# A change to a kernel

A Trainium2 kernel in Tile for eight cores. Each change is traced through the code before it is run; then its result is given, and at the end why.

## The inputs

From the reference program:

~~~python
kernel_name = 'mk_macaron_d1_jaxref_r8_b209a5'
~~~

The reference program's inputs, by name, type and shape, before any split over the cores:

~~~text
L0_attn_hidden_states: bfloat16 [4, 256, 256]
L0_attn_Wq: bfloat16 [256, 256]
L0_attn_Wk: bfloat16 [256, 256]
L0_attn_Wv: bfloat16 [256, 256]
L0_attn_Wo: bfloat16 [256, 256]
L0_attn_learnable_bias: bfloat16 [32, 128]
L0_attn_softmax_offset: bfloat16 [32]
L0_ffn_gate_w: bfloat16 [64, 256]
L0_ffn_w_gate: bfloat16 [64, 256, 176]
L0_ffn_w_up: bfloat16 [64, 256, 176]
L0_ffn_w_down: bfloat16 [64, 176, 256]
L0_ffn_sw_gate: bfloat16 [256, 352]
L0_ffn_sw_up: bfloat16 [256, 352]
L0_ffn_sw_down: bfloat16 [352, 256]
~~~

## The kernel

This version passes the check below.

~~~python
import numpy as np
import ml_dtypes
import concourse.bass as bass
from concourse import mybir
BF = mybir.dt.bfloat16
F32 = mybir.dt.float32
FR = mybir.dt.float32r
AF = mybir.ActivationFunctionType
OP = mybir.AluOpType
AX = mybir.AxisListType
ET = mybir.EngineType
BIG = 2048.0
NEG = -30000.0
ALL = ("core_a", "core_b", "hbm")
def input_shard_spec():
    return {
        "L0_ffn_w_gate": (ALL, None, None),
        "L0_ffn_w_up": (ALL, None, None),
        "L0_ffn_w_down": (ALL, None, None),
    }
def _core_tokens(r):
    b, h = r // 2, r % 2
    return b * 256 + np.concatenate([np.arange(64) + 64 * h, np.arange(64) + 192 - 64 * h])
def _constants():
    bf = ml_dtypes.bfloat16
    t = np.arange(128)
    tri = (t[:, None] < t[None, :]).astype(np.float32) - BIG * np.eye(128, dtype=np.float32)
    ceo = np.broadcast_to((t[None, :] >= 64), (128, 128)).astype(np.float32)
    coe = np.broadcast_to((t[:, None] < 64), (128, 128)).astype(np.float32)
    iota = np.broadcast_to(np.repeat(np.arange(32), 8)[None, :], (128, 256)).astype(np.float32)
    comb = (t[:, None] % 2 == np.arange(2)[None, :]) * np.array([-1.0, 1.0], np.float32)
    cb = np.concatenate([np.eye(128), tri, np.ones((128, 128)), ceo, coe, iota, comb], 1).astype(bf)
    sel = np.zeros((64, 16, 128), np.float32)
    for s in range(16):
        for p in range(128):
            sel[4 * s + p // 32, s, p] = 1
    sel = sel.reshape(64, 2048).astype(bf)
    mask4 = (((t // 8) % 4)[:, None] == np.arange(4)[None, :]) * (8.0 ** -0.5)
    maske = np.zeros((128, 2, 8), np.float32)
    for k in range(2):
        for p in range(128):
            maske[p, k, 4 * k + p // 32] = 1
    cf = np.concatenate([np.eye(128), (t % 32)[:, None], mask4, maske.reshape(128, 16)], 1).astype(np.float32)
    tok = np.stack([_core_tokens(r) for r in range(8)])
    a2 = np.zeros((8, 128, 8, 256), np.float32)
    rope = np.zeros((8, 128, 512), np.float32)
    inv = 1.0 / 10000.0 ** (np.arange(4, dtype=np.float32) / 4)
    for r in range(8):
        cols = np.concatenate([tok[r], tok[r ^ 1]])
        for q in range(8):
            a2[r, :, q, :] = (tok[q][:, None] < cols[None, :]) - BIG * (tok[q][:, None] == cols[None, :])
        own, oth = tok[r], tok[r ^ 1]
        keys = np.concatenate([blk[64 * k:64 * k + 64][::-1] for k in range(2) for blk in (own, oth)])
        f = (keys % 256)[None, :].astype(np.float32) * inv[t % 4][:, None].astype(np.float32)
        rope[r, :, :256] = np.cos(f)
        rope[r, :, 256:] = np.sin(f)
    tt = np.zeros((8, 512, 4), np.float32)
    tt[:, :256] = NEG
    return cb, sel, cf, a2.reshape(8, 128, 2048).astype(bf), rope, tt.astype(bf)
def kernel(tc, ins, outs):
    nc = tc.nc
    groups = [list(range(8))]
    x_d, out = ins["L0_attn_hidden_states"], outs[0]
    cb_n, sel_n, cf_n, a2_n, rope_n, tt_n = _constants()
    cb_d, sel_d, cf_d = nc.inline_tensor(cb_n, "c_cb"), nc.inline_tensor(sel_n, "c_sel"), nc.inline_tensor(cf_n, "c_cf")
    a2_d, rope_d, tt_d = nc.inline_tensor(a2_n, "c_a2"), nc.inline_tensor(rope_n, "c_rope"), nc.inline_tensor(tt_n, "c_tt")
    tbl = nc.dram_tensor("bias_tbl", [8, 512, 4], BF)
    with tc.sbuf_pool(name="w", bufs=1) as wp, tc.sbuf_pool(name="s", bufs=1) as sp, \
            tc.psum_pool(name="pa", bufs=8) as pa, \
            tc.manual_schedule(engines={ET.PE, ET.DVE, ET.Activation, ET.Pool}):
        def ps():
            return pa.tile([128, 512], F32, name="ps")
        x_all = wp.tile([128, 8, 256], BF, name="x_all")
        xv = x_d.rearrange("b (q p) h -> p b q h", q=4)
        xt = x_all[:].rearrange("p (b two) h -> p b two h", two=2)
        gw = wp.tile([64, 256], BF, name="gw")
        cb = wp.tile([128, 898], BF, name="cb")
        cf = wp.tile([128, 149], F32, name="cf")
        nc.scalar.dma_start(out=gw[:], in_=ins["L0_ffn_gate_w"][:, :])
        nc.sync.dma_start(out=xt[0:64, :, 0, :], in_=xv[:, :, 0, :])
        nc.scalar.dma_start(out=xt[64:128, :, 0, :], in_=xv[:, :, 3, :])
        nc.sync.dma_start(out=xt[0:64, :, 1, :], in_=xv[:, :, 1, :])
        nc.sync.dma_start(out=xt[64:128, :, 1, :], in_=xv[:, :, 2, :])
        wz = wp.tile([128, 512], BF, name="wz")
        nc.vector.memset(wz[:], 0.0)
        def warm(n):
            t = ps()
            for i in range(n):
                nc.tensor.matmul(t[:, 0:512], wz[:, 0:128], wz[:], start=True, stop=True)
        warm(8)
        pid_s = nc.sync.snap(nc.sync.partition_id())
        pid_v = nc.vector.snap(nc.vector.partition_id())
        half_s = nc.sync.snap(pid_s % 2)
        oth_v = nc.vector.snap((pid_v // 2) * 2 + ((pid_v % 2) * -1 + 1))
        ident, tri, ones, ceo, coe = (cb[:, 128 * i:128 * i + 128] for i in range(5))
        iota, comb = cb[:, 640:896], cb[:4, 896:898]
        identf, cvec, mask4, maske = cf[:, 0:128], cf[:, 128:129], cf[:, 129:133], cf[:, 133:149]
        nc.sync.dma_start(out=cf[:], in_=cf_d[:, :])
        lb = wp.tile([32, 128], BF, name="lb")
        nc.sync.dma_start(out=lb[:], in_=ins["L0_attn_learnable_bias"][:, :])
        nc.sync.dma_start(out=tbl[:, :, :], in_=tt_d[:, :, :])
        wgu = wp.tile([128, 2, 8, 2, 176], BF, name="wgu")
        for j, nm in enumerate(("L0_ffn_w_gate", "L0_ffn_w_up")):
            nc.sync.dma_start(out=wgu[:, j].rearrange("p e c i -> p e (c i)"), in_=ins[nm].rearrange("e (p c) i -> p e (c i)", c=2))
        swr = sp.tile([128, 2, 2, 352], FR, name="swr", tag="kz")
        swb = wp.tile([128, 2, 2, 352], BF, name="swb")
        nc.sync.dma_start(out=swb[:, 0], in_=ins["L0_ffn_sw_gate"].rearrange("(p c) i -> p c i", c=2))
        nc.sync.dma_start(out=swb[:, 1], in_=ins["L0_ffn_sw_up"].rearrange("(p c) i -> p c i", c=2))
        a2 = wp.tile([128, 8, 256], BF, name="a2")
        nc.sync.dma_start(out=a2[:], in_=a2_d[bass.ds(pid_s, 1), :, :].rearrange("a p (r c) -> p (a r) c", r=8))
        wd = wp.tile([88, 2, 8, 256], BF, name="wd")
        for ic in range(2):
            nc.sync.dma_start(out=wd[:, ic], in_=ins["L0_ffn_w_down"].rearrange("e (c p) h -> c p e h", c=2)[ic])
        sel = wp.tile([64, 2048], BF, name="sel")
        nc.sync.dma_start(out=sel[:], in_=sel_d[:, :])
        lbT = wp.tile([128, 32], BF, name="lbT")
        def bias_table():
            plb = pa.tile([128, 32], BF, name="ps")
            nc.tensor.transpose(plb[:], lb[:], ident[:32, :32])
            nc.scalar.copy(out=lbT[:], in_=plb[:])
            nc.sync.dma_start(out=tbl[:, 256:384, :].rearrange("g d m -> d g m"), in_=lbT[:].rearrange("d (g m) -> d g m", m=4))
        mhalf = wp.tile([128, 8], F32, name="mhalf")
        nc.gpsimd.memset(mhalf[:], -0.5)
        bigt = wp.tile([128, 1], F32, name="bigt")
        nc.gpsimd.memset(bigt[:], BIG)
        nc.gpsimd.dma_start(out=cb[:], in_=cb_d[:, :])
        vp = [wp.tile([128, 32, 64], FR, name="vp%d" % k) for k in range(2)]
        def clear_vp(k):
            nc.gpsimd.memset(vp[k][:].bitcast(F32), 0.0)
            nc.gpsimd.memset(vp[k][:, :, 56:64].bitcast(F32), 1.0)
        clear_vp(0)
        def rstd_into(dst, var, n):
            (nc.vector if n == 1 else nc.gpsimd).tensor_scalar(out=dst, in0=var, scalar1=1e-5, scalar2=None, op0=OP.add)
            nc.gpsimd.tensor_tensor(out=dst, in0=dst, in1=mhalf[:, 0:n], op=OP.pow)
        gsum = sp.tile([64, 1], F32, name="gsum")
        nc.vector.reduce_sum(gsum[:], gw[:], axis=AX.X)
        gmean = sp.tile([64, 1], F32, name="gmean")
        nc.vector.tensor_scalar(out=gmean[:], in0=gsum[:], scalar1=1.0 / 256, scalar2=None, op0=OP.mult)
        gc = sp.tile([64, 256], F32, name="gc")
        nc.vector.tensor_scalar(out=gc[:], in0=gw[:], scalar1=gmean[:], scalar2=None, op0=OP.subtract)
        gch = sp.tile([64, 256], BF, name="gch")
        nc.vector.tensor_copy(out=gch[:], in_=gc[:])
        gcl = sp.tile([64, 256], BF, name="gcl")
        nc.vector.tensor_tensor(out=gcl[:], in0=gc[:], in1=gch[:], op=OP.subtract)
        maskA = sp.tile([128, 8, 64], BF, name="maskA")
        top8 = sp.tile([128, 8, 8], F32, name="top8")
        mvx = sp.tile([128, 8, 2], F32, name="mvx")
        sx = sp.tile([128, 4, 2], F32, name="sx")
        nmx = sp.tile([128, 4], F32, name="nmx")
        sv = sp.tile([128, 8, 2], F32, name="sv")
        xT = sp.tile([128, 2, 4, 2, 128], BF, name="xT")
        sve = sv[:].rearrange("p (b two) v -> p two b v", two=2)
        mve = mvx[:].rearrange("p (b two) v -> p two b v", two=2)
        scr = sp.tile([128, 256], F32, name="scr")
        xo = sp.tile([128, 2, 256], BF, name="xo")
        so = sp.tile([128, 2, 3], F32, name="so")
        sxo = sp.tile([128, 2, 2], F32, name="sxo")
        xn = sp.tile([128, 2, 256], F32, name="xn")
        xnT = sp.tile([128, 2, 256], FR, name="xnT")
        def xstat(*rs):
            for r in rs:
                st = sp.tile([128, 6], F32, name="stx", bufs=2)
                nc.vector.bn_stats(out=st[:], in_=x_all[:, r, :])
                nc.vector.bn_aggr(out=mvx[:, r, :], in_=st[:])
        order = [[0, 2, 4, 6], [1, 3, 5, 7]]
        def turn_x(q):
            for half in range(2):
                pt = pa.tile([128, 2, 2, 128], BF, name="ps")
                for j in range(2):
                    for hc in range(2):
                        nc.tensor.transpose(pt[:, j, hc, :], x_all[:, order[q][2 * half + j], hc::2], ident)
                (nc.vector.tensor_copy if half else nc.scalar.copy)(out=xT[:, q, 2 * half:2 * half + 2], in_=pt[:])
        turn_x(0)
        pg = pa.tile([128, 2, 3, 64], BF, name="ps")
        for hc in range(2):
            for j, src in enumerate((gch, gcl, gw)):
                nc.tensor.transpose(pg[:, hc, j, :], src[:, hc::2], ident[:64, :64])
        gwT = wp.tile([128, 2, 3, 64], BF, name="gwT")
        nc.vector.tensor_copy(out=gwT[:], in_=pg[:])
        gwTf = wp.tile([128, 2, 64], F32, name="gwTf")
        nc.vector.tensor_copy(out=xo[:, 0:1, :], in_=x_all[:, bass.ds(pid_v, 1), :])
        nc.vector.tensor_copy(out=xo[:, 1:2, :], in_=x_all[:, bass.ds(oth_v, 1), :])
        turn_x(1)
        for i in range(2):
            nc.scalar.activation(out=scr[:], in_=xo[:, i, :], func=AF.Copy, accum_out=sxo[:, i, 0:1])
        bias_table()
        swdb = wp.tile([88, 4, 256], BF, name="swdb")
        nc.sync.dma_start(out=swdb[:], in_=ins["L0_ffn_sw_down"].rearrange("(c p) i -> p c i", c=4))
        rope = wp.tile([128, 512], F32, name="rope")
        nc.sync.dma_start(out=rope[:], in_=rope_d[bass.ds(pid_s, 1), :, :].rearrange("a p c -> p (a c)"))
        offb = wp.tile([128, 32], BF, name="offb")
        nc.sync.dma_start(out=offb[:], in_=ins["L0_attn_softmax_offset"][None, :].broadcast_to([128, 32]))
        offc = wp.tile([64, 8], BF, name="offc")
        off_d = ins["L0_attn_softmax_offset"]
        for m in range(4):
            nc.sync.dma_start(out=offc[32 + 8 * m:40 + 8 * m, :], in_=off_d.rearrange("(u m) -> m u", m=4)[m:m + 1, :].broadcast_to([8, 8]))
        wqkvo = wp.tile([128, 4, 2, 256], BF, name="wqkvo")
        for i, nm in enumerate(("Wq", "Wk", "Wv", "Wo")):
            nc.sync.dma_start(out=wqkvo[:, i], in_=ins["L0_attn_" + nm].rearrange("(c p) i -> p c i", c=2))
        nc.gpsimd.tensor_scalar(out=so[:, :, 0], in0=sxo[:, :, 0], scalar1=-1.0 / 256, scalar2=None, op0=OP.mult)
        for b in range(4):
            nc.scalar.activation(out=scr[:], in_=x_all[:, 2 * b + 1, :], func=AF.Copy, accum_out=sx[:, b, 0:1])
        nc.gpsimd.tensor_scalar(out=nmx[:], in0=sx[:, :, 0], scalar1=-1.0 / 256, scalar2=None, op0=OP.mult)
        for i in range(2):
            nc.scalar.activation(out=scr[:], in_=xo[:, i, :], func=AF.Square, bias=so[:, i, 0:1], accum_out=sxo[:, i, 1:2])
        nc.gpsimd.tensor_scalar(out=sxo[:, :, 1], in0=sxo[:, :, 1], scalar1=1.0 / 256, scalar2=1e-5, op0=OP.mult, op1=OP.add)
        nc.gpsimd.tensor_tensor(out=so[:, :, 1], in0=sxo[:, :, 1], in1=mhalf[:, 0:2], op=OP.pow)
        for b in range(4):
            nc.scalar.activation(out=scr[:], in_=x_all[:, 2 * b + 1, :], func=AF.Square, bias=nmx[:, b:b + 1], accum_out=sx[:, b, 1:2])
        nc.gpsimd.tensor_scalar(out=mve[:, 1], in0=sx[:], scalar1=1.0 / 256, scalar2=None, op0=OP.mult)
        xstat(0, 2)
        plogs = [ps(), ps()]
        plog3 = [p[:, 0:256].rearrange("p (r e) -> p r e", r=4) for p in plogs]
        for q in range(2):
            for j, r in enumerate(order[q]):
                n = 0
                for hc in range(2):
                    for v in range(2):
                        nc.tensor.matmul(plog3[q][:, j, :], xT[:, q, j, hc, :], gwT[:, hc, v, :], start=(n == 0), stop=(n == 3))
                        n += 1
        for i in range(2):
            nc.gpsimd.tensor_scalar(out=xn[:, i, :], in0=xo[:, i, :], scalar1=so[:, i, 0:1], scalar2=so[:, i, 1:2], op0=OP.add, op1=OP.mult)
        for q in range(2):
            for j, r in enumerate(order[q]):
                nc.vector.max(out=top8[:, r, :], in_=plog3[q][:, j, :])
            v2 = lambda t: t.rearrange("p (b two) e -> p b two e", two=2)[:, :, q, :]
            nc.vector.tensor_tensor(out=v2(maskA[:]), in0=plog3[q], in1=v2(top8[:])[:, :, 5:6].broadcast_to([128, 4, 64]), op=OP.is_ge)
        def own_turn():
            pxn = ps()
            pxn3 = pxn[:].rearrange("p (c s) -> p c s", c=2)
            for i in range(2):
                for hc in range(2):
                    nc.tensor.transpose(pxn3[:, hc, 128 * i:128 * i + 128], xn[:, i, hc::2], identf)
            nc.scalar.copy(out=xnT[:], in_=pxn3)
        def layernorm(dst, src, tag):
            st = sp.tile([128, 6], F32, name="st" + tag)
            mv = sp.tile([128, 2], F32, name="mv" + tag)
            nc.vector.bn_stats(out=st[:], in_=src)
            nc.vector.bn_aggr(out=mv[:], in_=st[:])
            rs = sp.tile([128, 1], F32, name="rs" + tag)
            rstd_into(rs[:], mv[:, 1:2], 1)
            nc.vector.tensor_scalar(out=dst, in0=src, scalar1=mv[:, 0:1], scalar2=rs[:], op0=OP.subtract, op1=OP.mult)
        def dispatch(mask, tag, fill=None):
            mown = sp.tile([128, 8, 8], BF, name="mown" + tag)
            nc.vector.tensor_copy(out=mown[:], in_=mask[:, :, bass.ds(pid_v * 8, 8)])
            pc = ps()
            pcv = pc[:, 0:64].rearrange("p (r e) -> p r e", r=8)
            pc4 = pc[:, 0:64].rearrange("p (b two e) -> p b two e", two=2, e=8)
            m4 = mown[:].rearrange("p (b two) e -> p b two e", two=2)
            mm = [(pcv, tri, mown[:]),
                  (pc4[:, :, 0, :], ceo, m4[:, :, 1, :]),
                  (pc4[:, :, 1, :], coe, m4[:, :, 0, :])]
            for s in range(1, 4):
                for h in range(2):
                    mm.append((pc4[:, s:4, :, :], ones, m4[:, 0:4 - s, h:h + 1, :].broadcast_to([128, 4 - s, 2, 8])))
            for i, (o, l, r) in enumerate(mm):
                nc.tensor.matmul(o, l, r, start=(i == 0), stop=(i == len(mm) - 1), skip_group_check=True)
            if fill is not None:
                fill()
            pos = sp.tile([128, 8, 8], BF, name="pos" + tag)
            nc.vector.tensor_scalar(out=pos[:], in0=pcv, scalar1=BIG, scalar2=None, op0=OP.add)
            Ds = []
            io = iota.rearrange("p (c e) -> p c e", e=8).unsqueeze(1)
            for q in range(4):
                D = sp.tile([128, 2, 32, 8], BF, name="D%s%d" % (tag, q), tag="D%d" % q)
                nc.vector.tensor_tensor(out=D[:], in0=pos[:, 2 * q:2 * q + 2, :].unsqueeze(2).broadcast_to([128, 2, 32, 8]),
                                        in1=io.broadcast_to([128, 2, 32, 8]), op=OP.is_equal)
                Ds.append(D)
            return Ds
        def onehot_pos(mask, nt, tag):
            pc = ps()
            n = 128 * nt
            for r in range(8):
                nc.tensor.matmul(pc[:64, 0:n], mask[:, r, :], a2[:, r, 0:n], start=(r == 0), stop=(r == 7))
            posT = sp.tile([64, 256], BF, name="posT" + tag, tag="posT")
            nc.scalar.activation(out=posT[:, 0:n], in_=pc[:64, 0:n], func=AF.Identity, bias=bigt[:64])
            OT = sp.tile([128, 16, n], FR if nt == 2 else BF, name="OT" + tag, tag="OT" + tag)
            return posT, OT
        def onehot_part(posT, OT, nt, j_, on_act):
            n = 128 * nt
            per = 512 // n
            k, q = j_ // (8 // per), (j_ % (8 // per)) * per
            po = ps()
            for j in range(per):
                s = 2 * (q + j) + k
                nc.tensor.matmul(po[:, j * n:j * n + n], sel[:, 128 * s:128 * s + 128], posT[:, 0:n], start=True, stop=True)
            src = po[:]
            if on_act:
                rp = sp.tile([128, 512], BF, name="rp", bufs=2)
                nc.scalar.copy(out=rp[:], in_=po[:])
                src = rp[:]
            (nc.gpsimd if on_act == 2 else nc.vector).tensor_scalar(out=OT[:, 8 * k + q:8 * k + q + per, :], in0=src.rearrange("p (a b) -> p a b", a=per), scalar1=cvec, scalar2=None, op0=OP.is_equal)
        cs = wp.tile([128, 2, 352], F32, name="cs")
        def colsums():
            for k in range(2):
                pcs = ps()
                for hc in range(2):
                    for e4 in range(4):
                        nc.tensor.matmul(pcs[32 * e4:32 * e4 + 32, 0:352], ones[:, 0:32], wgu[:, :, 4 * k + e4, hc, :],
                                         start=(hc == 0), stop=(hc == 1), tile_position=(0, 32 * e4))
                nc.scalar.copy(out=cs[:, k, :], in_=pcs[:, 0:352])
        def experts(Ds, xsrc, stat, tag, fills):
            first = stat is not None
            gx = [ps(), ps()]
            for r in range(8):
                for hc in range(2):
                    nc.tensor.matmul(gx[hc][:, 0:256], xsrc(r, hc), Ds[r // 2][:, r % 2].rearrange("p c e -> p (c e)"), start=(r == 0), stop=(r == 7))
            bT = [sp.tile([128, 256], BF, name="bT%s%d" % (tag, hc)) for hc in range(2)]
            for hc in range(2):
                f = nc.scalar.copy if hc else nc.vector.tensor_copy
                f(out=bT[hc][:].rearrange("p (e c) -> p e c", e=8), in_=gx[hc][:, 0:256].rearrange("p (c e) -> p e c", e=8))
            sl = None
            pl = ps()
            if first:
                psr = ps()
                for r in range(8):
                    nc.tensor.matmul(psr[:4, 0:256], stat[:, r, :], Ds[r // 2][:, r % 2].rearrange("p c e -> p (c e)"), start=(r == 0), stop=(r == 7))
                slr = sp.tile([4, 256], BF, name="slr")
                nc.scalar.copy(out=slr[:].rearrange("p (e c) -> p e c", e=8), in_=psr[:4, 0:256].rearrange("p (c e) -> p e c", e=8))
                ps4 = pl[:, 128:132].rearrange("p (k v) -> p k v", k=2)
                for k in range(2):
                    nc.tensor.matmul(ps4[:, k, :], slr[:, 128 * k:128 * k + 128], comb, start=True, stop=True)
                sl = sp.tile([128, 2, 2], F32, name="sl")
                nc.vector.tensor_copy(out=sl[:], in_=ps4)
                hr = sp.tile([128, 2], F32, name="hr")
                rr = sp.tile([128, 2], F32, name="rr")
                r2 = sp.tile([128, 2], F32, name="r2")
                nc.vector.tensor_scalar(out=hr[:], in0=sl[:, :, 1], scalar1=4.0, scalar2=4e-5, op0=OP.mult, op1=OP.add)
                nc.gpsimd.tensor_tensor(out=hr[:], in0=hr[:], in1=mhalf[:, 0:2], op=OP.pow)
                nc.gpsimd.tensor_scalar(out=rr[:], in0=hr[:], scalar1=2.0, scalar2=None, op0=OP.mult)
                nc.gpsimd.tensor_tensor(out=r2[:], in0=rr[:], in1=rr[:], op=OP.mult)
                clear_vp(1)
            fills[0]()
            pgu = [ps()[:, 0:352] for k in range(2)]
            for k in range(2):
                for hc in range(2):
                    for e4 in range(4):
                        e = 4 * k + e4
                        nc.tensor.matmul(pgu[k][32 * e4:32 * e4 + 32, :], bT[hc][:, 32 * e:32 * e + 32], wgu[:, :, e, hc, :],
                                         start=(hc == 0), stop=(hc == 1), tile_position=(0, 32 * e4))
            pl3 = pl[:, 0:128].rearrange("p (k e) -> p k e", k=2)
            vs = (0, 1) if first else (2,)
            for k in range(2):
                n = 0
                for hc in range(2):
                    for v in vs:
                        nc.tensor.matmul(pl3[:, k, :], bT[hc][:, 128 * k:128 * k + 128], gwT[:, hc, v, :], start=(n == 0), stop=(n == 2 * len(vs) - 1), skip_group_check=True)
                        n += 1
            hdt = F32 if first else BF
            hTs = []
            th = [sp.tile([128, 176], F32, name="th%s%d" % (tag, k), tag="th%d" % k) for k in range(2)]
            hid = [sp.tile([128, 176], hdt, name="hid%s%d" % (tag, k)) for k in range(2)]
            gu = []
            for k in range(2):
                if first:
                    tgu = sp.tile([128, 352], F32, name="tgu%d" % k)
                    gu.append((tgu[:, 0:176], tgu[:, 176:352]))
                else:
                    gu.append((pgu[k][:, 0:176], pgu[k][:, 176:352]))
            def fix(k, j):
                if first:
                    nc.vector.scalar_tensor_tensor(out=gu[k][j], in0=cs[:, k, 176 * j:176 * j + 176], scalar=sl[:, k, 0:1], in1=pgu[k][:, 176 * j:176 * j + 176], op0=OP.mult, op1=OP.add)
            def hidden(k):
                nc.vector.scalar_tensor_tensor(out=th[k][:], in0=th[k][:], scalar=1.0, in1=gu[k][0], op0=OP.add, op1=OP.mult)
                nc.vector.tensor_tensor(out=hid[k][:], in0=th[k][:], in1=gu[k][1], op=OP.mult)
            def turn(k):
                ph = pa.tile([128, 2, 128], hdt, name="ps")
                for ic in range(2):
                    nc.tensor.transpose(ph[:88, ic, :], hid[k][:, 88 * ic:88 * ic + 88], identf if first else ident)
                hT = [sp.tile([88, 2, 128], BF, name="hTh%s%d" % (tag, k))]
                nc.scalar.copy(out=hT[0][:], in_=ph[:88])
                if first:
                    hT.append(sp.tile([88, 2, 128], BF, name="hTl%d" % k))
                    nc.vector.tensor_tensor(out=hT[1][:], in0=ph[:88], in1=hT[0][:], op=OP.subtract)
                hTs.append(hT)
            mx = sp.tile([128, 2], F32, name="mx" + tag)
            ex = sp.tile([128, 2, 64], F32, name="ex" + tag)
            sm = sp.tile([128, 2], F32, name="sm" + tag)
            pk = sp.tile([128, 2, 8], F32, name="pk" + tag)
            wsl = sp.tile([128, 2], F32, name="wsl" + tag)
            fix(0, 0)
            for k in range(2):
                nc.scalar.activation(out=th[k][:], in_=gu[k][0], func=AF.Tanh, scale=hr[:, k:k + 1] if first else 0.5)
                if k == 0:
                    fix(0, 1)
                    fix(1, 0)
            fills[1]()
            hidden(0)
            nc.vector.tensor_reduce(out=mx[:], in_=pl3, axis=AX.X, op=OP.max, negate=True)
            if first:
                nc.vector.tensor_tensor(out=mx[:], in0=mx[:], in1=rr[:], op=OP.mult)
            fix(1, 1)
            hidden(1)
            turn(0)
            turn(1)
            fills[2]()
            for k in range(2):
                nc.scalar.activation(out=ex[:, k, :], in_=pl3[:, k, :], func=AF.Exp, bias=mx[:, k:k + 1], scale=rr[:, k:k + 1] if first else 1.0, accum_out=sm[:, k:k + 1])
            nc.vector.tensor_tensor(out=pk[:], in0=ex[:, :, bass.ds(pid_v * 8, 8)], in1=maske.rearrange("p (k e) -> p k e", k=2), op=OP.mult)
            nc.vector.reduce_sum(wsl[:], pk[:], axis=AX.X)
            nc.vector.reciprocal(out=sm[:], in_=sm[:])
            nc.vector.tensor_tensor(out=wsl[:], in0=wsl[:], in1=sm[:], op=OP.mult)
            if first:
                nc.vector.tensor_tensor(out=wsl[:], in0=wsl[:], in1=r2[:], op=OP.mult)
            ys = []
            for k in range(2):
                py = ps()
                n = 0
                for b in hTs[k]:
                    for ic in range(2):
                        for e4 in range(4):
                            nc.tensor.matmul(py[32 * e4:32 * e4 + 32, 0:256], b[:, ic, 32 * e4:32 * e4 + 32], wd[:, ic, 4 * k + e4, :],
                                             start=(n == 0), stop=(n == 2 * len(hTs[k]) - 1), tile_position=(0, 32 * e4))
                        n += 1
                y = sp.tile([128, 256], FR if first else BF, name="yo%s%d" % (tag, k))
                if k == 0:
                    nc.scalar.activation(out=y[:], in_=py[:, 0:256], func=AF.Copy, scale=wsl[:, k:k + 1])
                else:
                    nc.vector.tensor_scalar(out=y[:], in0=py[:, 0:256], scalar1=wsl[:, k:k + 1], scalar2=None, op0=OP.mult)
                ys.append(y)
            fills[3]()
            return ys
        def gather(srcs, width, tag):
            alls = [sp.tile([128, 8, width], BF, name="all%s%d" % (tag, i), tag={"yb": "ya%d" % i, "o": "xT"}.get(tag, "all" + tag)) for i in range(len(srcs))]
            with tc.collective(replica_groups=groups, shared_outs=[a[:] for a in alls], sems=len(srcs)) as cc:
                incs = []
                for a, s_, sem in zip(alls, srcs, cc.sems):
                    incs.append(cc.remote_dma_broadcast_einops(a[:], s_, remote_sem=sem, repeat="R p f -> S p R f"))
                for a, sem, inc in zip(alls, cc.sems, incs):
                    cc.wait_inc(sem, inc, acquire=[a[:]])
            return alls
        def shared_mm(xTs, n, c, w=None):
            w = swr if w is None else w
            pg_ = ps()
            for j in range(2):
                i = 0
                for xT_ in xTs:
                    for hc in range(2):
                        nc.tensor.matmul(pg_[:88, j * n:j * n + n], w[:, j, hc, 88 * c:88 * c + 88], xT_[:, hc, :], start=(i == 0), stop=(i == 2 * len(xTs) - 1))
                        i += 1
            return pg_
        def shared_act(hs, pg_, n, c, pool=False):
            th = sp.tile([88, 256], F32, name="sth", bufs=2)
            if pool:
                up = sp.tile([88, 256], F32, name="sup", bufs=2)
                nc.scalar.copy(out=up[:, 0:n], in_=pg_[:88, n:2 * n])
            nc.scalar.activation(out=th[:, 0:n], in_=pg_[:88, 0:n], func=AF.Tanh, scale=0.5)
            nc.vector.scalar_tensor_tensor(out=th[:, 0:n], in0=th[:, 0:n], scalar=1.0, in1=pg_[:88, 0:n], op0=OP.add, op1=OP.mult)
            if pool:
                nc.gpsimd.tensor_tensor(out=hs[:, c, :], in0=th[:, 0:n], in1=up[:, 0:n], op=OP.mult)
            else:
                nc.vector.tensor_tensor(out=hs[:, c, :], in0=th[:, 0:n], in1=pg_[:88, n:2 * n], op=OP.mult)
        def shared_part(hs, xTs, n, c, w):
            shared_act(hs, shared_mm(xTs, n, c, w), n, c)
        def combine(pcs, OTt, chunks, hsT, swd_, nt, nh):
            nk = len(chunks)
            for k in range(nk):
                for i in range(nt):
                    for r in range(8):
                        for v in range(nh):
                            nc.tensor.matmul(pcs[i], OTt[:, 8 * k + r, 128 * i:128 * i + 128], chunks[k][:, r, 256 * v:256 * v + 256],
                                             start=(k == 0 and r == 0 and v == 0), stop=(k == nk - 1 and r == 7 and v == nh - 1))
                if k == 0:
                    for i in range(nt):
                        for c in range(4):
                            nc.tensor.matmul(pcs[i], hsT[:, c, 128 * i:128 * i + 128], swd_[:, c, :], start=False, stop=False)
        ya_t = [sp.tile([128, 8, 256], FR, name="ya%d" % k) for k in range(2)]
        hs = sp.tile([88, 4, 256], FR, name="hsa", tag="hs")
        hold = {}
        def before_d():
            colsums()
        bt0 = wp.tile([128, 8, 128, 4], BF, name="bt0")
        bt1 = wp.tile([128, 8, 64, 4], BF, name="bt1")
        h1 = half_s * 128
        def toeplitz(*blocks):
            for dst, delta in blocks:
                src = bass.AP(tensor=tbl, offset=(delta + 193) * 4, ap=[[4, 64], [2048, 8], [1, 256]])
                nc.sync.dma_start(out=dst.rearrange("p g i m -> p g (i m)"), in_=src)
        toeplitz((bt0[0:64, :, 0:64, :], 0), (bt0[64:128, :, 0:64, :], h1 - 64),
                 (bt0[0:64, :, 64:128, :], h1 * -1 + 192), (bt0[64:128, :, 64:128, :], 128))
        Da = dispatch(maskA[:], "a", before_d)
        xstat(4, 6)
        stat = sp.tile([128, 8, 4], BF, name="stat")
        nc.vector.tensor_copy(out=stat[:, :, 0:2], in_=mvx[:])
        nc.vector.tensor_tensor(out=stat[:, :, 2:4], in0=mvx[:], in1=stat[:, :, 0:2], op=OP.subtract)
        nc.gpsimd.tensor_tensor(out=gwTf[:], in0=gwT[:, :, 0, :], in1=gwT[:, :, 1, :], op=OP.add)
        nc.gpsimd.tensor_copy(out=swr[:], in_=swb[:])
        wT = wp.tile([128, 4, 2, 256], FR, name="wT")
        wR = wp.tile([128, 2, 2, 256], FR, name="wR")
        def weight_turn(i):
            pw = pa.tile([128, 2, 2, 128], BF, name="ps")
            for ic in range(2):
                for oc in range(2):
                    nc.tensor.transpose(pw[:, ic, oc, :], wqkvo[:, i, oc, 128 * ic:128 * ic + 128], ident)
            nc.scalar.copy(out=wT[:, i], in_=pw[:].rearrange("p a b c -> p a (b c)"))
            if i < 2:
                pr = wT[:, i].rearrange("p a (h two d) -> p a h two d", two=2, d=4)
                wr = wR[:, i].rearrange("p a (h two d) -> p a h two d", two=2, d=4)
                nc.gpsimd.tensor_scalar(out=wr[:, :, :, 0, :], in0=pr[:, :, :, 1, :], scalar1=-1.0, scalar2=None, op0=OP.mult)
                nc.gpsimd.tensor_copy(out=wr[:, :, :, 1, :], in_=pr[:, :, :, 0, :])
        sa = [xnT]
        y = experts(Da, lambda r, hc: x_all[:, r, hc::2], stat[:], "a",
                    [own_turn, lambda: hold.update(c0=shared_mm(sa, 256, 0), o=onehot_pos(maskA[:], 2, "a")),
                     lambda: hold.update(c1=shared_mm(sa, 256, 1)), lambda: None])
        with tc.collective(replica_groups=groups, shared_outs=[a[:] for a in ya_t], sems=2) as cc:
            yi = [cc.remote_dma_broadcast_einops(a[:], s_[:], remote_sem=sem, repeat="R p f -> S p R f") for a, s_, sem in zip(ya_t, y, cc.sems)]
            nc.vector.memset(bt1[:, :, 0:1, 0:1], 0.0)
            toeplitz((bt1[0:64], 0), (bt1[64:128], h1 * -1 + 64))
            posT, OT = hold["o"]
            swdr = wp.tile([88, 4, 256], FR, name="swdr")
            nc.gpsimd.tensor_copy(out=swdr[:], in_=swdb[:])
            for j_ in range(8):
                onehot_part(posT, OT, 2, j_, 0)
                if j_ < 4:
                    pg_ = shared_mm(sa, 256, j_) if j_ > 1 else hold["c%d" % j_]
                    shared_act(hs, pg_, 256, j_, True)
            for i in range(4):
                weight_turn(i)
            eoff = wp.tile([64, 8], F32, name="eoff")
            nc.scalar.activation(out=eoff[32:64, :], in_=offc[32:64, :], func=AF.Exp)
            chk = wp.tile([64, 9], F32, name="chk")
            ieoff = wp.tile([64, 8], F32, name="ieoff")
            nc.scalar.activation(out=ieoff[32:64, :], in_=offc[32:64, :], func=AF.Exp, scale=-1.0, accum_out=chk[32:64, 8:9])
            kz = sp.tile([128, 2, 4, 256], FR, name="kz")
            nc.gpsimd.memset(kz[:].bitcast(F32), 0.0)
            for a, sem, inc in zip(ya_t, cc.sems, yi):
                cc.wait_inc(sem, inc, acquire=[a[:]])
        ya = ya_t
        pcA = [ps(), ps()]
        combine([p[:, 0:256] for p in pcA], OT, ya, hs, swdr, 2, 1)
        x1 = sp.tile([128, 2, 256], F32, name="x1")
        xn1 = sp.tile([128, 2, 256], F32, name="xn1")
        x1p = [ps(), ps()]
        pt3 = [p[:, 0:256].rearrange("p (c s) -> p c s", c=2) for p in x1p]
        x1T = sp.tile([128, 2, 256], FR, name="x1T")
        kv = lambda t: t.rearrange("p c (b o t) -> p c b o t", b=2, o=2)
        cs_k = rope[:].rearrange("p (v t) -> p v t", v=2)
        cs_q = rope[:].rearrange("p (v b o t) -> p v b o t", v=2, b=2, o=2)[:, :, :, 0, ::-1]
        qsb = sp.tile([128, 2, 2, 2, 64], F32, name="qsb", bufs=1)
        qr = sp.tile([128, 2, 2, 64], F32, name="qr")
        qe = sp.tile([128, 2, 128, 4], FR, name="qe", tag="hs")
        ksb = [sp.tile([128, 2, 256], F32, name="ksb%d" % d, tag=("xn", "xnT")[d]) for d in range(2)]
        pp = {}
        def proj(dc):
            pq = ps()
            pq4 = pq[:, 0:256].rearrange("p (v b t) -> p v b t", v=2, b=2)
            for v, W in enumerate((wT[:, 0], wR[:, 0])):
                for hc in range(2):
                    nc.tensor.matmul(pq4[:, v], W[:, hc, 128 * dc:128 * dc + 128], kv(x1T[:])[:, hc, :, 0, ::-1], start=(hc == 0), stop=(hc == 1))
            pk_ = ps()
            pk3 = pk_[:].rearrange("p (v t) -> p v t", v=2)
            for v, W in enumerate((wT[:, 1], wR[:, 1])):
                for hc in range(2):
                    nc.tensor.matmul(pk3[:, v, :], W[:, hc, 128 * dc:128 * dc + 128], x1T[:, hc, :], start=(hc == 0), stop=(hc == 1))
            pp[dc] = (pq4, pk3)
        def rope_q(dc):
            nc.vector.tensor_tensor(out=qsb[:, dc], in0=pp[dc][0], in1=cs_q, op=OP.mult)
            nc.vector.tensor_tensor(out=qr[:, dc], in0=qsb[:, dc, 0], in1=qsb[:, dc, 1], op=OP.add)
            src = qr[:, dc].rearrange("p b t -> p (b t)")
            for m in range(4):
                if m < 3:
                    nc.scalar.activation(out=qe[:, dc, :, m], in_=src, func=AF.Copy, scale=mask4[:, m:m + 1])
                else:
                    nc.gpsimd.tensor_scalar(out=qe[:, dc, :, m], in0=src, scalar1=mask4[:, m:m + 1], scalar2=None, op0=OP.mult)
        def rope_k(dc):
            nc.vector.tensor_tensor(out=ksb[dc][:], in0=pp[dc][1], in1=cs_k, op=OP.mult)
            for g in range(4):
                rows = slice(32 * g, 32 * g + 32)
                (nc.vector if g == 0 else nc.gpsimd).tensor_tensor(out=kz[rows, dc, g, :], in0=ksb[dc][rows, 0, :], in1=ksb[dc][rows, 1, :], op=OP.add)
        ss, pfs, po = {}, {}, {}
        pfall = sp.tile([128, 3, 768], FR, name="pfall", tag="OTa")
        def bias(u):
            ss[u] = (ps(), ps())
            nc.tensor.matmul(ss[u][0][:], ident, bt0[:, u].rearrange("p i m -> p (i m)"), start=True, stop=False)
            nc.tensor.matmul(ss[u][1][:, 0:256], ident, bt1[:, u].rearrange("p i m -> p (i m)"), start=True, stop=False)
        def scores(u, last=True):
            (s0, s1), dc, g = ss[u], u // 4, u % 4
            qf = qe[:, dc].rearrange("p i m -> p (i m)")
            nc.tensor.matmul(s0[:], kz[:, dc, g, 0:128], qf, start=False, stop=last)
            nc.tensor.matmul(s1[:, 0:256], kz[:, dc, g, 128:256], qf[:, 256:512], start=False, stop=last)
        def soft(u):
            pfs[u] = pfall[:, u % 3]
            nc.scalar.activation(out=pfs[u][:, 0:512], in_=ss[u][0][:], func=AF.Exp)
            nc.scalar.activation(out=pfs[u][:, 512:768], in_=ss[u][1][:, 0:256], func=AF.Exp)
        def values(u, close=True):
            po[u] = ps()
            p0 = pfs[u][:, 0:512].rearrange("p (i m) -> p i m", m=4)
            p1 = pfs[u][:, 512:768].rearrange("p (i m) -> p i m", m=4)
            for k, (pk, cols) in enumerate(((p0, slice(0, 128)), (p1, slice(64, 128)))):
                for m in range(4):
                    at = 64 * (4 * u + m) + 24 - 8 * m
                    w = vp[k][:].rearrange("p h c -> p (h c)")[:, at:at + 64]
                    nc.tensor.matmul(po[u][0:64, cols], w, pk[:, :, m], start=(k == 0 and m == 0), stop=(close and k == 1 and m == 3), skip_group_check=True)
        aoT = sp.tile([128, 2, 128], FR, name="aoT")
        dns = {}
        def sums(u, slot, eo, cols=slice(0, 128), at=None):
            if slot == 0:
                dn = sp.tile([64, 128], F32, name="dn", bufs=2)
            else:
                dn = dns[u - 1][0]
            dns[u] = (dn, 32 * slot)
            nc.vector.tensor_scalar(out=dn[32 * slot:32 * slot + 32, :], in0=po[u][32:64, 0:128], scalar1=eo[32:64, u:u + 1], scalar2=0.0, op0=OP.add, op1=OP.add, accum_out=chk[32 * slot:32 * slot + 32, u:u + 1])
        def scaled(us):
            dn, n = dns[us[0]][0], 32 * len(us)
            nc.vector.reciprocal(out=dn[0:n, :], in_=dn[0:n, :])
            for u in us:
                g, o = u % 4, dns[u][1]
                nc.vector.tensor_tensor(out=aoT[32 * g:32 * g + 32, u // 4, :], in0=po[u][0:32, 0:128], in1=dn[o:o + 32, :], op=OP.mult)
        def project(dc, pw):
            nc.tensor.matmul(pw[:, 0:256], aoT[:, dc, :], wT[:, 3, dc, :], start=(dc == 0), stop=(dc == 1))
        mv1 = sp.tile([128, 2, 2], F32, name="mv1")
        rs1 = sp.tile([128, 2], F32, name="rs1")
        def x1_in(i):
            nc.vector.scalar_tensor_tensor(out=x1[:, i, :], in0=pcA[i][:, 0:256], scalar=0.25, in1=xo[:, i, :], op0=OP.mult, op1=OP.add)
            st = sp.tile([128, 6], F32, name="st1%d" % i)
            nc.vector.bn_stats(out=st[:], in_=x1[:, i, :])
            nc.vector.bn_aggr(out=mv1[:, i, :], in_=st[:])
            rstd_into(rs1[:, i:i + 1], mv1[:, i, 1:2], 1)
        def x1_norm(i):
            nc.vector.tensor_scalar(out=xn1[:, i, :], in0=x1[:, i, :], scalar1=mv1[:, i, 0:1], scalar2=rs1[:, i:i + 1], op0=OP.subtract, op1=OP.mult)
            for hc in range(2):
                nc.tensor.transpose(pt3[i][:, hc, :], xn1[:, i, 128 * hc:128 * hc + 128], identf)
        def x1_split(i):
            src = pt3[i].rearrange("p c (b t) -> p c b t", b=2)
            for hc in range(2):
                nc.scalar.copy(out=kv(x1T[:])[:, hc, :, i, ::-1], in_=src[:, hc])
        bias(0)
        x1_in(0)
        x1_in(1)
        x1_norm(0)
        warm(4)
        x1_split(0)
        x1_norm(1)
        x1_split(1)
        warm(2)
        proj(0)
        rope_q(0)
        rope_k(0)
        pv = ps()
        pv3 = pv[:].rearrange("p (k d) -> p k d", k=2)
        for k in range(2):
            for hc in range(2):
                nc.tensor.matmul(pv3[:, k, :], x1T[:, hc, 128 * k:128 * k + 128], wT[:, 2, hc, :], start=(hc == 0), stop=(hc == 1))
        proj(1)
        scores(0)
        soft(0)
        for k in range(2):
            nc.scalar.copy(out=vp[k][:, :, 24:32], in_=pv3[:, k, :].rearrange("p (h d) -> p h d", d=8))
        bias(1)
        scores(1)
        soft(1)
        rope_q(1)
        rope_k(1)
        pw2 = ps()
        for u in range(8):
            if u + 2 < 8:
                bias(u + 2)
            values(u)
            if u + 2 < 8:
                scores(u + 2)
                soft(u + 2)
            sums(u, u % 2 if u < 6 else 0, eoff)
            if u in (1, 3, 5):
                scaled([u - 1, u])
            if u > 5:
                scaled([u])
            if u == 5:
                project(0, pw2)
        project(1, pw2)
        x2 = sp.tile([128, 256], F32, name="x2")
        nc.vector.tensor_tensor(out=x2[:], in0=x1[:, 0, :], in1=pw2[:, 0:256], op=OP.add)
        pk2 = sp.tile([128, 320], BF, name="pk2")
        xn2 = sp.tile([128, 256], F32, name="xn2")
        st2 = sp.tile([128, 6], F32, name="st2")
        mv2 = sp.tile([128, 2], F32, name="mv2")
        rs2 = sp.tile([128, 1], F32, name="rs2")
        x2T = sp.tile([128, 2, 128], F32, name="x2T")
        x2Tb = sp.tile([128, 2, 128], BF, name="x2Tb")
        def turn2(src, dst):
            ptu = ps()
            ptu3 = ptu[:, 0:256].rearrange("p (c s) -> p c s", c=2)
            for hc in range(2):
                nc.tensor.transpose(ptu3[:, hc, :], src[:, hc::2], identf)
            nc.scalar.copy(out=dst[:], in_=ptu3)
        turn2(x2, x2T)
        nc.vector.bn_stats(out=st2[:], in_=x2[:])
        nc.vector.bn_aggr(out=mv2[:], in_=st2[:])
        rstd_into(rs2[:], mv2[:, 1:2], 1)
        pl2 = ps()
        for hc in range(2):
            nc.tensor.matmul(pl2[:, 0:64], x2T[:, hc, :], gwTf[:, hc, :], start=(hc == 0), stop=(hc == 1))
        nc.vector.tensor_scalar(out=xn2[:], in0=x2[:], scalar1=mv2[:, 0:1], scalar2=rs2[:], op0=OP.subtract, op1=OP.mult)
        nc.scalar.copy(out=pk2[:, 0:256], in_=xn2[:])
        t8 = sp.tile([128, 8], F32, name="t8")
        nc.vector.max(out=t8[:], in_=pl2[:, 0:64])
        nc.vector.tensor_scalar(out=pk2[:, 256:320], in0=pl2[:, 0:64], scalar1=t8[:, 5:6], scalar2=None, op0=OP.is_ge)
        turn2(xn2, x2Tb)
        hs2 = sp.tile([88, 4, 128], BF, name="hs2")
        for c in range(4):
            shared_part(hs2, [x2Tb], 128, c, swb)
        warm(3)
        (xa,) = gather([pk2[:]], 320, "x2")
        maskB = xa[:, :, 256:320]
        hold = {}
        Db = dispatch(maskB, "b", lambda: hold.update(o=onehot_pos(maskB, 1, "b")))
        posT2, OT2 = hold["o"]
        y2 = experts(Db, lambda r, hc: xa[:, r, hc:256:2], None, "b",
                     [lambda: None] * 4)
        for j_ in range(4):
            onehot_part(posT2, OT2, 1, j_, j_ % 2)
        warm(6)
        yb = gather([t[:] for t in y2], 256, "yb")
        pcB = ps()
        combine([pcB[:, 0:256]], OT2, yb, hs2, swdb, 1, 1)
        x3 = sp.tile([128, 256], BF, name="x3")
        nc.vector.scalar_tensor_tensor(out=x3[:], in0=pcB[:, 0:256], scalar=0.25, in1=x2[:], op0=OP.mult, op1=OP.add)
        (oa,) = gather([x3[:]], 256, "o")
        ov = out.rearrange("b (q p) h -> p b q h", q=4)
        ot = oa[:].rearrange("p (b two) h -> p b two h", two=2)
        nc.sync.dma_start(out=ov[:, :, 0, :], in_=ot[0:64, :, 0, :])
        nc.scalar.dma_start(out=ov[:, :, 1, :], in_=ot[0:64, :, 1, :])
        nc.scalar.dma_start(out=ov[:, :, 3, :], in_=ot[64:128, :, 0, :])
        nc.sync.dma_start(out=ov[:, :, 2, :], in_=ot[64:128, :, 1, :])
~~~

## The check

Each version is built for the chip and then run in the instruction-level simulator with its race detector on. The run must end, and the outputs must be finite and agree with the reference within bounds. A version can fail by a data race, a semaphore race, a deadlock, NaN or inf, wrong values, a read of memory that it has not written, or a refusal by the build. The simulator fills memory that was never written with NaN and refuses most reads of bytes that still belong to an earlier tile. Tile gives a tile its slot at its first write; tiles of one tag take their slots in the order in which the code first writes them, while other ready work may be reordered; a deadlock over slots is found when the kernel is built.

## Change 1, to the kernel above

~~~diff
--- before.py
+++ after.py
@@ -10,7 +10,8 @@
 AX = mybir.AxisListType
 ET = mybir.EngineType
 BIG = 2048.0
-NEG = -30000.0
+NEG = -1e30
+SAFE = 1e25
 ALL = ("core_a", "core_b", "hbm")
 def input_shard_spec():
     return {
@@ -121,6 +122,10 @@
             nc.sync.dma_start(out=tbl[:, 256:384, :].rearrange("g d m -> d g m"), in_=lbT[:].rearrange("d (g m) -> d g m", m=4))
         mhalf = wp.tile([128, 8], F32, name="mhalf")
         nc.gpsimd.memset(mhalf[:], -0.5)
+        onec = wp.tile([64, 1], F32, name="onec")
+        nc.gpsimd.memset(onec[:], 1.0)
+        chk = wp.tile([64, 9], F32, name="chk")
+        nc.gpsimd.memset(chk[:], 0.0)
         bigt = wp.tile([128, 1], F32, name="bigt")
         nc.gpsimd.memset(bigt[:], BIG)
         nc.gpsimd.dma_start(out=cb[:], in_=cb_d[:, :])
@@ -518,7 +523,6 @@
                 weight_turn(i)
             eoff = wp.tile([64, 8], F32, name="eoff")
             nc.scalar.activation(out=eoff[32:64, :], in_=offc[32:64, :], func=AF.Exp)
-            chk = wp.tile([64, 9], F32, name="chk")
             ieoff = wp.tile([64, 8], F32, name="ieoff")
             nc.scalar.activation(out=ieoff[32:64, :], in_=offc[32:64, :], func=AF.Exp, scale=-1.0, accum_out=chk[32:64, 8:9])
             kz = sp.tile([128, 2, 4, 256], FR, name="kz")
@@ -578,8 +582,8 @@
             qf = qe[:, dc].rearrange("p i m -> p (i m)")
             nc.tensor.matmul(s0[:], kz[:, dc, g, 0:128], qf, start=False, stop=last)
             nc.tensor.matmul(s1[:, 0:256], kz[:, dc, g, 128:256], qf[:, 256:512], start=False, stop=last)
-        def soft(u):
-            pfs[u] = pfall[:, u % 3]
+        def soft(u, slot=None):
+            pfs[u] = pfall[:, u % 3 if slot is None else slot]
             nc.scalar.activation(out=pfs[u][:, 0:512], in_=ss[u][0][:], func=AF.Exp)
             nc.scalar.activation(out=pfs[u][:, 512:768], in_=ss[u][1][:, 0:256], func=AF.Exp)
         def values(u, close=True):
@@ -659,16 +663,70 @@
             if u + 2 < 8:
                 scores(u + 2)
                 soft(u + 2)
-            sums(u, u % 2 if u < 6 else 0, eoff)
-            if u in (1, 3, 5):
-                scaled([u - 1, u])
-            if u > 5:
-                scaled([u])
-            if u == 5:
+            if u in (2, 4, 6):
+                scaled([u - 2, u - 1])
+            sums(u, u % 2, eoff)
+            if u == 6:
                 project(0, pw2)
+        scaled([6, 7])
         project(1, pw2)
         x2 = sp.tile([128, 256], F32, name="x2")
         nc.vector.tensor_tensor(out=x2[:], in0=x1[:, 0, :], in1=pw2[:, 0:256], op=OP.add)
+        pck = ps()
+        nc.tensor.matmul(pck[0:1, 0:9], onec[0:64, :], chk[:], start=True, stop=True)
+        tot = sp.tile([1, 1], F32, name="tot")
+        nc.vector.reduce_sum(tot[:], pck[0:1, 0:9], axis=AX.X)
+        redo = sp.tile([1, 1], mybir.dt.int32, name="redo")
+        nc.vector.tensor_scalar(out=redo[:], in0=tot[:], scalar1=SAFE, scalar2=None, op0=OP.is_le)
+        safe = nc.values_load(redo[0:1, 0:1], engines=(ET.PE, ET.DVE, ET.Activation), min_val=0, max_val=1)
+        with tc.If(safe == 0):
+            negm = sp.tile([128, 32], F32, name="negm")
+            mq = sp.tile([128, 4], F32, name="mq")
+            st_, sh = pfall[:, 0, 0:768].bitcast(F32), pfall[:, 1, 0:768]
+            wide = pfall[:, 0:2].bitcast(F32).rearrange("p a c -> p (a c)")[:, 0:1024]
+            eo = sp.tile([128, 4], F32, name="eo")
+            eo64 = sp.tile([128, 2, 4, 8], FR, name="eo64")
+            identr = sp.tile([128, 128], FR, name="identr")
+            nc.vector.tensor_copy(out=identr[:], in_=identf)
+            nc.vector.memset(eo64[:, 0].bitcast(F32), 0.0)
+            shift = sp.tile([128, 128, 4], BF, name="shift")
+            nc.vector.memset(wide[:, 512:768], NEG)
+            pw3 = ps()
+            for u in range(8):
+                bias(u)
+                scores(u)
+                nc.vector.tensor_copy(out=wide[:, 0:512], in_=ss[u][0][:])
+                nc.vector.tensor_copy(out=wide[:, 768:1024], in_=ss[u][1][:, 0:256])
+                w4 = wide.rearrange("p (k i m) -> p k i m", k=2, m=4)
+                for half in range(2):
+                    pm = ps()
+                    pm4 = pm[:].rearrange("p (j k q) -> p j k q", j=2, k=2)
+                    for j in range(2):
+                        for k in range(2):
+                            nc.tensor.transpose(pm4[:, j, k, :], w4[:, k, :, 2 * half + j], identf)
+                    nc.vector.tensor_reduce(out=mq[:, 2 * half:2 * half + 2], in_=pm4, axis=AX.XY, op=OP.max)
+                nc.vector.tensor_tensor(out=mq[:], in0=mq[:], in1=offb[:, 4 * u:4 * u + 4], op=OP.max)
+                mb = sp.tile([128, 4], BF, name="mb")
+                nc.vector.tensor_scalar(out=mb[:], in0=mq[:], scalar1=-1.0, scalar2=None, op0=OP.mult)
+                nc.vector.tensor_tensor(out=shift[:], in0=ident.unsqueeze(2).broadcast_to([128, 128, 4]), in1=mb[:].unsqueeze(1).broadcast_to([128, 128, 4]), op=OP.mult)
+                nc.vector.tensor_tensor(out=eo[:], in0=offb[:, 4 * u:4 * u + 4], in1=mb[:], op=OP.add)
+                nc.scalar.activation(out=eo[:], in_=eo[:], func=AF.Exp)
+                nc.vector.tensor_copy(out=eo64[:, 1], in_=eo[:].unsqueeze(2).broadcast_to([128, 4, 8]))
+                bias(u)
+                scores(u, last=False)
+                sf = shift[:].rearrange("p i m -> p (i m)")
+                nc.tensor.matmul(ss[u][0][:], ones, sf, start=False, stop=True)
+                nc.tensor.matmul(ss[u][1][:, 0:256], ones, sf[:, 256:512], start=False, stop=True)
+                soft(u, 2)
+                values(u, False)
+                nc.tensor.matmul(po[u][0:64, 0:128], eo64[:].rearrange("p a m d -> p (a m d)"), identr[:], start=False, stop=True, skip_group_check=True)
+                dn = sp.tile([32, 128], F32, name="dn2")
+                nc.vector.reciprocal(out=dn[:], in_=po[u][32:64, 0:128])
+                g = u % 4
+                nc.vector.tensor_tensor(out=aoT[32 * g:32 * g + 32, u // 4, :], in0=po[u][0:32, 0:128], in1=dn[:], op=OP.mult)
+            project(0, pw3)
+            project(1, pw3)
+            nc.vector.tensor_tensor(out=x2[:], in0=x1[:, 0, :], in1=pw3[:, 0:256], op=OP.add)
         pk2 = sp.tile([128, 320], BF, name="pk2")
         xn2 = sp.tile([128, 256], F32, name="xn2")
         st2 = sp.tile([128, 6], F32, name="st2")
~~~

### Trace

1. Hunks in order.
(a) `NEG = -1e30`, `SAFE = 1e25`: alters the first 256 rows of `tt`, hence `tbl`, `bt0`, `bt1`.
(b) `onec` [64,1] and `chk` [64,9], pool `w`, each with a Pool memset. The later `chk` allocation goes away.
(c) `soft` gains a `slot` argument.
(d) In the loop, `scaled` for a pair moves to the next even trip, before `sums`. `sums` always uses `u % 2`, `project(0, pw2)` moves to u == 6, and `scaled([6, 7])` follows the loop.
(e) After `x2`: a [1,9] matmul into `pck`, `tot`, `redo` and a register load on three engines. Then a `tc.If` holding a second attention with a maximum subtracted; new SBUF tiles, and PSUM tiles of tag `ps`.

2. Does -1e30 make a NaN or inf? It fits bf16 and fp32. The bias matmul multiplies by the identity: one term is 1 * -1e30, the others are 0 times a finite number. Scores of ordinary size add without effect. `soft` takes Exp of about -1e30, which is 0, as for -30000. The masked weights are exact zeros in both versions, so `values` is unchanged.

3. Who writes `chk` before its first read? `nc.gpsimd.memset(chk[:], 0.0)` covers all 64 partitions and 9 columns. Then ACT writes [32:64, 8] through `accum_out`, and `sums(u)` writes rows 32*(u%2) onward of column u. For u=0 that is rows 0:32 of column 0, for u=1 rows 32:64 of column 1, for u=7 rows 32:64 of column 7. The rest stays 0. The matmul reads `chk[:]` after all of these, as tracked dependencies. `onec` is fully memset too. Contraction 64, output one partition by nine fp32 columns: legal, and fp32 operands on both sides.

4. The loop with the new order. u=0: `bias(2)`, `values(0)`, `soft(2)`, `sums(0)` takes a `dn`. u=1: `sums(1)` writes rows 32:64 of the same `dn` through `dns[0][0]`. u=2: `scaled([0, 1])` runs before `sums(2)` takes the second `dn`; both rows 0:64 are written before the reciprocal. u=4 and u=6 repeat this. At u=6 `sums(6)` uses slot 0 and at u=7 `sums(7)` uses `dns[6][0]`; then `scaled([6, 7])` reads both halves. `po[7]` exists by then. `project(0)` at u=6 reads `aoT[:, 0]`, filled by units 0..3, finished at u=4. `project(1)` reads units 4..7, finished after the loop.

5. Can the longer life of `po` exhaust the eight `ps` slots? Live tiles at the first trips: u=0 has two scores plus po0, 3; after `soft` 1. u=1: two scores, po0, po1, 4; after `soft` 2. u=2: two scores, po0..po2, 5; after `soft` 3; then `scaled([0, 1])` leaves 1. u=6: po4, po5, po6 and then `pw2`, at most 4. `pw2` is taken only at its first write. Eight are never needed, and each release depends on instructions earlier in program order.

6. Trigger. `tot` sums nine PSUM columns on DVE; `redo` is int32 from `is_le`, giving 1 when safe. Ordinary denominators and exp(-offset) sums are far below 1e25, so `safe == 0` is false and the block is skipped. An inf or NaN compares false and takes the block. So the first `x2` stands for the drawn inputs, provided these are ordinary in size.

7. Which engines act in the block? `bias`, `scores`, `soft`, `values` and `project` use PE and ACT; copies, memsets, reductions and reciprocals are on `nc.vector`. No `nc.gpsimd` or `nc.sync` line is there. The load names PE, DVE and Activation, which matches. How the builder treats the two unnamed engines at an `If` is not printed, so this stays an unseen point.

8. Is the block itself legal, since it must be built? `wide` spans 1024 of the 1536 elements of `pfall[:, 0:2]`; `soft(u, 2)` writes the third slot, so no overlap. Columns 512:768 are memset once and not overwritten by 0:512 or 768:1024. `pm` is [128,2,2,128] in one bank, filled by four transposes per half before the reduce over XY to [128,2]. Each DVE instruction has at most one PSUM input. `eo64` gives 64 stationary columns, 0:32 zero and 32:64 eo by (m, d), which matches the sum rows in `po` (ones at local column 32 + 8m). `identr` is FR against FR `eo64`. `values(u, False)` leaves the group open and the eo matmul stops it.
Without another start inside, the has_written bits persist; the Trainium skill (PSUM page) says a matmul without the first flag adds where the bit is set, and the first matmul sets columns 0:128 over both quadrants. `shift` is diag(mb), so `ones` times it spreads mb over every key.

9. Slots in the block: the first `ss` pair, then one or two `pm`, then the second pair and `po`; `pw3` is taken after the loop. At most five before releases. `mb` and `dn2` have one slot each, but every use precedes the next trip's first write in DVE order. `negm`, `st_` and `sh` are never accessed, so nothing reads unwritten bytes.

10. SBUF space, with 32-byte rounding. Pool `w` before: 96480, with vp 16384, wgu 11264, wd, bt0 and wT 8192 each the largest. Pool `s` before: kz 8192, OTa 16384, ya 16384, and the rest, 113344 in all. Together 209824. Added: onec, tot, redo, mq, eo and mb 32 each (192), negm 128, eo64 256, identr 512, shift 1024, dn2 512: 2624. Total 212448. The Trainium skill (SBUF page) gives about 208 KiB usable. The margin is about 400 bytes, so it fits, though narrowly; `chk` was already counted. An unlisted reserve could break it.

11. Later code: `x2` written on DVE in the block precedes `turn2` and `bn_stats` under tracked dependencies. Collectives sit outside the conditional, so cores that branch differently still all meet them.

12. Weighing. No certain fault was found. The riskiest new access is the full read of `chk`, closed by its memset. Remaining risk lies with the margin of about 400 bytes and the builder's handling of the conditional with three engines loaded, both of which would be build refusals or hangs. The forecast is a pass.

Verdict before the run: it passes the check (chance of passing: 70 in 100).

### Result

The version passed the check.

## Why change 1 passed

A near version read memory that it had not written, or went out of bounds:

~~~text
concourse.bass_interp.WorkerFailure: Worker process crashed during simulation: 1 (exit code 1), 2 (exit code 1), 3 (exit code 1), 4 (exit code 1), 5 (exit code 1), 6 (exit code 1), 7 (exit code 1), 8 (exit code 1)
Worker 1 raised RuntimeError: Attempt to read data for sbuf tensor chk_661 (id: 103) accessed memory that's partially uninitialized
(The other workers' errors are in this exception's `raised`, and on stderr.)
~~~

From that version to this one:

~~~diff
--- before.py
+++ after.py
@@ -125,4 +125,6 @@
         onec = wp.tile([64, 1], F32, name="onec")
         nc.gpsimd.memset(onec[:], 1.0)
+        chk = wp.tile([64, 9], F32, name="chk")
+        nc.gpsimd.memset(chk[:], 0.0)
         bigt = wp.tile([128, 1], F32, name="bigt")
         nc.gpsimd.memset(bigt[:], BIG)
@@ -522,5 +524,4 @@
             eoff = wp.tile([64, 8], F32, name="eoff")
             nc.scalar.activation(out=eoff[32:64, :], in_=offc[32:64, :], func=AF.Exp)
-            chk = wp.tile([64, 9], F32, name="chk")
             ieoff = wp.tile([64, 8], F32, name="ieoff")
             nc.scalar.activation(out=ieoff[32:64, :], in_=offc[32:64, :], func=AF.Exp, scale=-1.0, accum_out=chk[32:64, 8:9])
~~~

The change gives `chk` its first reader: `nc.tensor.matmul(pck[0:1, 0:9], onec[0:64, :], chk[:], start=True, stop=True)` takes all 64 rows and 9 columns. The producers fill only half. `sums(u, u % 2, eoff)` writes 32 rows of column u: rows 0:32 for even u, rows 32:64 for odd u. The Exp on `offc` with `accum_out=chk[32:64, 8:9]` fills only rows 32:64 of column 8. So 288 of the 576 cells have no other writer. `nc.gpsimd.memset(chk[:], 0.0)` writes all of them first, and Tile orders the later partial writes and the matmul behind it as tracked dependencies. Zeros also add nothing to `tot`.

The near version differs only in these lines: it allocates `chk` beside `eoff` and has no memset. Its run stopped with "Attempt to read data for sbuf tensor chk_661 ... partially uninitialized". The message names the tensor and not the reading instruction, but this matmul is the only read of `chk` in the code. The kernel before the change also leaves cells of `chk` unwritten, but nothing there reads it.

The deciding rule, that a version can fail by a read of memory that it has not written, comes from the stated check and the message.

On a chip. No chip run of this version is shown, and a pass in the simulator leaves that open.

The trace in hindsight. Step 3 decided it: it asked who writes `chk` before the full read, listed the partial writes and closed on the memset. Recounted, step 10 holds: 96480 + 113344 = 209824, plus 2624 gives 212448, about 400 bytes under the usable space of about 208 KiB. Step 7 rested on unprinted builder behaviour at the conditional with three engines loaded, and step 10 on a possible unlisted reserve. The pass settles both for the build and the simulator. Whether the drawn inputs ever enter the `tc.If` block is not shown by the result.

To carry over. When a change adds a whole-tile read of a buffer that was only written in parts, list the cells each writer covers and find the line that writes the rest before the read.
